# A change to a kernel

A Trainium2 kernel in raw Bass. Each change is traced through the code before it is run; then its result is given, and at the end why.

## The inputs

From the reference program:

~~~python
kernel_name = 'mk_gnn_preln_d4_gnn_r32_57c94d'
~~~

The reference program's inputs, by name, type and shape:

~~~text
x: float32 [3125, 64]
src: int32 [50000]
dst: int32 [50000]
edge_attr_16: float32 [50000, 16]
edge_attr_3: float32 [50000, 3]
edge_weight: float32 [50000]
L0_gnn_We: float32 [16, 64]
L0_gnn_be: float32 [64]
L0_gnn_W1: float32 [64, 64]
L0_gnn_b1: float32 [64]
L0_gnn_W2: float32 [64, 64]
L0_gnn_b2: float32 [64]
L2_gnn_W_node: float32 [3, 64, 64]
L2_gnn_W_e1: float32 [3, 3, 64]
L2_gnn_b_e1: float32 [3, 64]
L2_gnn_W_e2: float32 [3, 64, 64]
L2_gnn_b_e2: float32 [3, 64]
L2_gnn_Wa1: float32 [3, 131, 64]
L2_gnn_ba1: float32 [3, 64]
L2_gnn_Wa2: float32 [3, 64, 1]
L2_gnn_ba2: float32 [3, 1]
L2_gnn_bias: float32 [3, 64]
L2_gnn_ln_g: float32 [3, 64]
L2_gnn_ln_b: float32 [3, 64]
L3_gnn_W: float32 [64, 128]
L3_gnn_bn_gamma: float32 [64]
L3_gnn_bn_beta: float32 [64]
L3_gnn_bn_mean: float32 [64]
L3_gnn_bn_var: float32 [64]
~~~

## The kernel

This version passes the check below. Parts that the changes do not touch are left out, as marked.

~~~python
from contextlib import ExitStack
import concourse.bass as bass
from concourse import mybir
F32 = mybir.dt.float32
BF16 = mybir.dt.bfloat16
F16 = mybir.dt.float16
I16 = mybir.dt.int16
I32 = mybir.dt.int32
ALU = mybir.AluOpType
ACT = mybir.ActivationFunctionType
AX_X = mybir.AxisListType.X
N, E, D = 3125, 50000, 64
LO, HI = 125, 25
EP, EJ = 125, 400
DA, DB = 16, 3
T = 416
K = 4
U = 8
CH = 4
UC = U // CH
CT = K * UC
BODY = K * U
NB = T // BODY
assert NB * BODY == T and T >= E // 128 + HI
R = 4
STEPS, ALPHA = 10, 0.1
LAYERS = 3
LN_EPS = 1e-5
C = 24
C_ATT3, C_ONE, C_W, C_KEY, C_OTHER = DA, DA + DB, DA + DB + 1, DA + DB + 2, DA + DB + 3
C2, C2_KEY, C2_OTHER = 4, 0, 1
SG = 8
G2 = EJ // SG // 2
ROUND = 12582912.0
CB = 4
CG = -(-HI // CB)
CW = CB * LO
BINS = HI * CG
PER2 = 11
PER_U = (5, 6)
PER_BODY = PER2 * U // 2
STEPS_D = NB * PER_BODY
TABLE_W = 576
assert STEPS_D >= T - 1 + BINS - HI and STEPS_D <= TABLE_W and HI - (CG - 1) * CB == 1
EV = 2
EO = 4
DB0 = 6
NR = 8
GROUPS = (3, 3, 3, 3, 2, 3)
NG = len(GROUPS)
GROUP_AT = [NR + sum(GROUPS[:g]) for g in range(NG)]
assert NR + sum(GROUPS) == HI and GROUPS[-1] * CW <= HI * D
LATE_G = min(g for g in range(NG) if GROUP_AT[g] + GROUPS[g] > (CG - 2) * CB)
TURN_BANK = (6, 7, 5)
assert NR <= (CG - 2) * CB
GR, GC, GP = 4, EJ // 4, 32
CHUNKS = [4] + [8] * 12
CHUNK_AT = [sum(CHUNKS[:c]) for c in range(len(CHUNKS))]
NC_ = len(CHUNKS)
CR = max(CHUNKS)
assert sum(CHUNKS) == GC and GR * CHUNKS[0] == 2 * SG and CR * GR == 2 * 2 * SG
JR = 8
EP_L0, EP_L2, EP_L3 = 0, 1, 1 + LAYERS
AB, AP, MW = 7, 68, 96
assert (AB - 1) * AP + MW <= 512 and 4 * AB >= HI and AP > D
ACC_LAST = (HI - 1) // AB * 512 + (HI - 1) % AB * AP
QB = 4
NQ = -(-HI // QB)
def gnn_kernel(nc, x, src, dst, edge_attr_16, edge_attr_3, edge_weight,
# ... lines 70 to 72 left out
    with ExitStack() as ctx:
        def sb(name, shape, dt=F32):
            return ctx.enter_context(nc.sbuf_tensor(name, shape, dt))
        def sem(name):
            return ctx.enter_context(nc.semaphore(name))
        rows_dst = nc.dram_tensor("rows_dst", [128 * T, C], F32).ap()
        rows_src = nc.dram_tensor("rows_src", [128 * T, C2], F32).ap()
        dense = nc.dram_tensor("dense", [CG, 128, HI, CW], F32).ap()
        table = nc.dram_tensor("table", [N, D], F32).ap()
        table2 = nc.dram_tensor("table2", [N, 2 * D], F32).ap()
        pair_rows = nc.dram_tensor("pair_rows", [GR, GC, EP], F16).ap()
        dst_rows = nc.dram_tensor("dst_rows", [GR, GC, EP], F16).ap()
        steps_of = nc.dram_tensor("steps_of", [3, BINS + 1], F32).ap()
        starts = nc.dram_tensor("starts", [2, HI], F32).ap()
# ... lines 87 to 150 left out
        WORDS = 35700
# ... lines 152 to 168 left out
        TABLES = 4 * TABLE_W + BINS + 1
        KEEP_FROM = WORDS - TABLES - HI * (CG * CB)
        used[0] = KEEP_FROM
        assert KEEP_FROM % 4 == 0 and TABLE_W % 4 == 0 and PER_BODY % 4 == 0
        bank_of = carve([1, TABLE_W], I32)
        need = carve([1, TABLE_W], I32)
# ... lines 175 to 280 left out
        ps = ctx.enter_context(nc.psum_tensor("ps", [128, 8, 512], F32))
        flat = ps[:].rearrange("p b c -> p (b c)")
        def count_of(q):
            return min(QB, HI - q * QB)
        def projected_bank(q, side, width):
            return ps[0:LO, q % 3 * 2 + side, 0:QB // 2 * width].rearrange("p (j c) -> p j c", c=width)
        def projected(q, first, last, width):
            n = count_of(q)
            if n == 1:
                return ps[0:LO, q % 3 * 2, first:last].unsqueeze(1)
            return ps[0:LO, q % 3 * 2:q % 3 * 2 + 2, 0:QB // 2 * width].rearrange("p i (j c) -> p j i c", c=width)[:, :, :, first:last]
        def group_of(a, q, first=0, last=D):
            a = a[:, q * QB:q * QB + count_of(q), first:last]
            return a if count_of(q) == 1 else a.rearrange("p (j i) c -> p j i c", i=2)
        def over_group(a, q):
            return a.unsqueeze(1).to_broadcast([LO, 1, D]) if count_of(q) == 1 else a.unsqueeze(1).unsqueeze(1).to_broadcast([LO, QB // 2, 2, D])
        def turned_pairs(q):
            return ps[:, 6 + q % 2, 0:QB // 2 * 128].rearrange("p (j c) -> p j c", c=128)
        def groups_before(ph):
            return ph * NQ
        def hidden_half(side, n):
            return ps[side * D:(side + 1) * D, side, 0:n * 128].rearrange("p (j c) -> p j c", c=128)[:, :, 0:LO]
        def mlp_bank(q, side):
            return ps[0:LO, 2 + q % 2 * 2 + side, 0:QB // 2 * D].rearrange("p (j d) -> p j d", d=D)
        def mlp_out(q):
            if count_of(q) == 1:
                return ps[0:LO, 2 + q % 2 * 2, 0:D].unsqueeze(1)
            return ps[0:LO, 2 + q % 2 * 2:4 + q % 2 * 2, 0:QB // 2 * D].rearrange("p i (j d) -> p j i d", d=D)
        FB = HI // AB
        acc_full = ps[0:LO, 0:FB, 0:AB * AP].rearrange("p g (b c) -> p g b c", b=AB)
        acc_rest = ps[0:LO, FB, 0:(HI - FB * AB) * AP].rearrange("p (b c) -> p b c", c=AP)
        def in_full(a):
            return a[:, 0:FB * AB].rearrange("p (g b) d -> p g b d", g=FB)
        def in_rest(a):
            return a[:, FB * AB:HI]
        def lin(u):
            return ps[:, 4 + u % 2, 0:K * D].rearrange("p (k d) -> p k d", k=K)
        LT = 3 * D
        local_ps = ps[:, 4:6, 0:2 * LT].rearrange("p q (k s d) -> p q k s d", k=2, s=3)
        edge_ps = ps[:, 4:6, 2 * LT:2 * LT + 2 * D].rearrange("p q (k d) -> p q k d", k=2)
        def payT0(v_):
            return ps[0:K * C, 4 + v_ % 2, K * D:K * D + 128]
        def payT_ps(bank):
            return ps[0:K * C, bank, 0:128]
# ... lines 325 to 352 left out
        pay_in = [sem(f"pay_in{c}") for c in range(CH)]
        gathered = [sem(f"gathered{u}") for u in range(U)]
        slots_free = sem("slots_free")
        acc_done = sem("acc_done")
# ... lines 357 to 431 left out
        def layer_loads(l):
            a = [(wn[0:D, :], W_node[l]), (wn[D:128, :], W_node[l]), (wa1[:, 0, :], Wa1[l, D:2 * D]), (wa1[:, 1, :], Wa1[l, 0:D]),
                 (we2[0:D, 0:D], W_e2[l]), (we2[D:2 * D, D:2 * D], W_e2[l]),
                 (wa2r[:], Wa2[l].rearrange("c o -> (c o)").partition_broadcast(128)),
                 (ba2c[:], ba2[l].partition_broadcast(128)),
                 (be2r[:], b_e2[l].partition_broadcast(LO))]
            for k in range(K):
                q, f = k // 2, (k % 2) * D
                r, o = C * k + C_ATT3, C * k + C_ONE
                a += [(wz[r:r + DB, k, :], Wa1[l, 2 * D:2 * D + DB]), (wz[o:o + 1, k, :], ba1[l].unsqueeze(0)),
                      (wt[r:r + DB, q, f:f + D], W_e1[l]), (wt[o:o + 1, q, f:f + D], b_e1[l].unsqueeze(0))]
            return a
        LW = 9 + 4 * K
        def norm_loads(l):
            return [(biasr[:], bias2[l].partition_broadcast(LO)), (lngr[:], ln_g[l].partition_broadcast(LO)),
                    (lnbr[:], ln_b[l].partition_broadcast(LO))]
        def hold(eng, semaphore, value):
            eng.wait_ge(semaphore, value)
            eng.sem_inc(held, 1)
        def load_values(eng, at_, lowest, highest):
            _, values = nc.values_load_multi_w_load_instructions(
                at_, engines=(eng.engine,), min_val=lowest, max_val=highest, skip_runtime_bounds_check_because=
                "the tables are worked out from counts of edges, and every entry is within its bounds by construction")
            return values
        def load_counts(eng, at_, lowest, highest):
            _, values = nc.values_load_multi_w_load_instructions(at_, engines=(eng.engine,), min_val=lowest, max_val=highest)
            return values
        def first_step(u):
            return u // 2 * PER2 + u % 2 * PER_U[0]
        def fours(eng, tables):
            held_values = {}
            def fetch(i, u):
                lo_, hi_ = first_step(u) // 4, (first_step(u) + PER_U[u % 2] - 1) // 4
                for q in range(lo_, hi_ + 1):
                    if u == 0 or q > (first_step(u) - 1) // 4:
                        for name, (table_, lowest, highest) in tables.items():
                            values = load_values(eng, table_[0:1, bass.ds(i * PER_BODY + 4 * q, 4)], lowest, highest)
                            for k in range(4):
                                held_values[name, 4 * q + k] = values[k]
            return held_values, fetch
        def over_units(ops, turn):
            for u in range(U):
                turn(0, u, min(u, 2), True)
            with ops.Fori(1, NB - 1) as i:
                for u in range(U):
                    turn(i, u, 2, True)
            for u in range(U):
                turn(NB - 1, u, 2, u + 1 < U)
        def of(array, v):
            return array[:, v % R]
        block = ctx.enter_context(nc.Block())
        @block.sync
        def _(sp):
            sp.dma_start(key_i[:, 1, :], dst.rearrange("(p j) -> p j", p=EP)).then_inc(loaded0, 16)
            sp.dma_start(key_i[:, 0, :], src.rearrange("(p j) -> p j", p=EP)).then_inc(loaded0, 16)
            for to, frm in loads:
                sp.dma_start(to, frm).then_inc(loaded, 16)
            sp.dma_start(wgt, edge_weight.rearrange("(p j) -> p j", p=EP)).then_inc(at_loaded, 16)
            sp.wait_ge(keys_copied, 2)
            for s, to in enumerate((pair_rows, dst_rows)):
                sp.dma_start(to.rearrange("g r e -> r g e"),
                             turned_keys[:, s, :].rearrange("r (g e) -> r g e", g=GR)).then_inc(keys_out, 16)
            sp.wait_ge(keys_out, 16 * 2)
            def load_pairs(c):
                r0, n = CHUNK_AT[c], CHUNKS[c]
                sp.dma_start(pair_in[:, c % 2, :, 0:n * EP],
                             pair_rows[:, r0:r0 + n, :].rearrange("g r e -> g (r e)").partition_broadcast(EP)).then_inc(pair_loaded[c % 2], 16)
            def load_dsts(m):
                r0, n = CHUNK_AT[m % NC_], CHUNKS[m % NC_]
                for g in range(GR):
                    sp.dma_start(dst_in[GP * g:GP * (g + 1), m % 2, 0:n * EP],
                                 dst_rows[g, r0:r0 + n, :].rearrange("r e -> (r e)").partition_broadcast(GP)).then_inc(dst_loaded[m % 2], 16)
            for c in range(2):
                load_pairs(c)
                load_dsts(c)
            sp.wait_ge(consts, 2)
            by_part = rows_dst.rearrange("(p t) c -> p t c", p=128)
            for i in range(8):
                n = T // 8
                sp.dma_start(by_part[:, i * n:(i + 1) * n, :], fill).then_inc(filled, 16)
            sp.dma_start(at16, edge_attr_16.rearrange("(p j) c -> p j c", p=EP)).then_inc(at16_loaded, 16)
            sp.dma_start(at3, edge_attr_3.rearrange("(p j) c -> p j c", p=EP)).then_inc(at_loaded, 16)
            for c in range(2, NC_):
                sp.wait_ge(compared, GR * sum(CHUNKS[0:c - 1]))
                load_pairs(c)
                sp.wait_ge(oneT_ready, c - 1)
                load_dsts(c)
            for to, frm in block_loads:
                sp.dma_start(to, frm).then_inc(loaded, 16)
            for i in range(4):
                n = T // 4
                sp.dma_start(rows_src.rearrange("(p t) c -> p t c", p=128)[:, i * n:(i + 1) * n, :], fill2).then_inc(src_filled, 16)
            for m in range(NC_, 2 * NC_):
                sp.wait_ge(oneT_ready, m - 1)
                load_dsts(m)
            sp.wait_ge(starts_made, 1)
            for x in range(3):
                sp.dma_start(steps_of[x, 1:BINS + 1].rearrange("(d g) -> d g", d=HI), step_of_bin[:, x, :]).then_inc(starts_out, 16)
            for x in range(3):
                sp.dma_start(steps_of[x:x + 1, 0:1], zero).then_inc(starts_out, 16)
            sp.dma_start(starts[0].unsqueeze(1), d_start[0:HI, :]).then_inc(starts_out, 16)
            sp.dma_start(starts[1].unsqueeze(0), start_of[0:1, :]).then_inc(starts_out, 16)
            sp.wait_ge(starts_out, 16 * 8)
            for h, (b0, n) in enumerate(((0, LO), (LO, BINS - LO))):
                for x, first in enumerate((1, 1, 1, 0, 0)):
                    sp.dma_start(bin_col[0:n, 2 * x + h:2 * x + h + 1],
                                 steps_of[(0, 1, 2, 1, 2)[x], first + b0:first + b0 + n].unsqueeze(1)).then_inc(starts_in, 16)
            for x in range(2):
                sp.dma_start(start_col[0:HI, x:x + 1], starts[x].unsqueeze(1)).then_inc(starts_in, 16)
            sp.dma_start(bin_end_f[:, 0:BINS - 1], steps_of[0:1, 2:BINS + 1]).then_inc(starts_in, 16)
            def write_projected(to, frm, ph):
                for q in range(NQ):
                    sp.wait_ge(proj_read, groups_before(ph) + (q + 2))
                    bl = slice(q * QB, q * QB + count_of(q))
                    for p in (slice(0, 112), slice(112, LO)):
                        sp.dma_start(to[p, bl], frm[p, bl]).then_inc(table_in, 16)
            def write_table(to, frm, n):
                sp.wait_ge(node_ready, n + 1)
                for p in (slice(0, 112), slice(112, LO)):
                    sp.dma_start(to[p], frm[p]).then_inc(table_in, 16)
            def stream(ep, frm, to):
                view = frm.rearrange("(p t) c -> p t c", p=128)
                with sp.Fori(0, NB) as i:
                    m = ep * NB + i
                    for c in range(CH):
                        sp.wait_ge(slots_free, m * U + (c + 1) * UC)
                        sp.dma_start(to[:, c, :, :], view[:, bass.ds(i * BODY + c * CT, CT), :]).then_inc(pay_in[c], 16)
            table_sb = table.rearrange("(p h) d -> p h d", p=LO)
            table2_sb = table2.rearrange("(p h) d -> p h d", p=LO)
            write_table(table_sb, hs[:], EP_L0)
            for h in range(2):
                sp.wait_ge(scattered[h], 16 * SG * G2)
            sp.wait_ge(blk_ready, 1)
            quarter = T // 4
            for i in range(4):
                ts = slice(i * quarter, (i + 1) * quarter)
                sp.dma_start(all_rows[:, ts, :], by_part[:, ts, :]).then_inc(all_in, 16)
            stream(EP_L0, rows_dst, pay)
            sp.wait_ge(acc_done, 1)
            for g in range(EO):
                sp.wait_ge(ev_out[g], 16 * (1 + len(range(g, BINS, EO))))
            for c in range(CG - 1):
                sp.dma_start(kept[:, c], dense[c, :, 0:NR, :]).then_inc(kept_in, 16)
            sp.dma_start(kept_last, dense[CG - 1, :, :, 0:LO]).then_inc(kept_in, 16)
            sp.wait_ge(layer1_start, 1)
            with sp.Fori(0, STEPS) as s:
                with sp.Fori(0, CG - 1) as c:
                    for g in range(NG):
                        sp.wait_ge(slot_used, (s * (CG - 1) + c) * NG + (g + 1))
                        if g == NG - 1:
                            sp.wait_ge(last_slot_free, 1)
                        sp.dma_start(slots[g], dense[bass.ds(c, 1), :, GROUP_AT[g]:GROUP_AT[g] + GROUPS[g], :].rearrange(
                            "o p b w -> (o p) b w")).then_inc(slot_in[g], 16)
            for l in range(LAYERS):
                sp.wait_ge(acc_done, l + EP_L2)
                for to, frm in layer_loads(l):
                    sp.dma_start(to, frm).then_inc(layer_w, 16)
                sp.wait_ge(layer_w_free, l + 1)
                for to, frm in norm_loads(l):
                    sp.dma_start(to, frm).then_inc(norm_w, 16)
                write_projected(table2_sb, tab2, l + 1)
                stream(l + EP_L2, rows_dst, pay)
            write_projected(table_sb, t1[:], LAYERS + 1)
            for h in range(2):
                sp.wait_ge(scattered[h], 2 * 16 * SG * G2)
            stream(EP_L3, rows_src, pay2)
            sp.wait_ge(node_ready, EP_L3 + 2)
            sp.dma_start(out.rearrange("(p h) d -> p h d", p=LO), xs[:]).then_inc(out_done, 16)
            sp.wait_ge(out_done, 16)
        @block.gpsimd
        def _(pool):
            nc.gpsimd.iota(iota_row[:], [[1, 128]], base=0, channel_multiplier=0, allow_small_or_imprecise_dtypes=True)
            nc.gpsimd.iota(iota_p[:], [[0, 1]], base=0, channel_multiplier=1, allow_small_or_imprecise_dtypes=True)
            nc.gpsimd.iota(iota_t, [[1, TABLE_W]], base=0, channel_multiplier=0, allow_small_or_imprecise_dtypes=True)
            nc.gpsimd.iota(iota_d, [[0, GR], [1, GP]], base=0, channel_multiplier=0, allow_small_or_imprecise_dtypes=True)
            nc.gpsimd.iota(iota_g, [[1, GR], [0, GP]], base=0, channel_multiplier=0, allow_small_or_imprecise_dtypes=True)
            nc.gpsimd.memset(earlier[:, :, 0:1], 0.0)
            nc.gpsimd.memset(one_each[:], 1.0)
            nc.gpsimd.memset(all_d[:], 1.0)
            nc.gpsimd.memset(zero[:], 0.0)
            nc.gpsimd.memset(bin_col[:], 0.0)
            pool.drain()
            pool.sem_inc(consts, 1)
            nc.gpsimd.memset(stage[:, :, :, 0:C_ONE], 0.0)
            nc.gpsimd.memset(stage[:, :, :, C_ONE:C_ONE + 1], 1.0)
            nc.gpsimd.memset(stage[:, :, :, C_ONE + 1:C], 0.0)
            nc.gpsimd.memset(wl0[:], 0.0)
            nc.gpsimd.memset(wz[:], 0.0)
            nc.gpsimd.memset(wt[:], 0.0)
            nc.gpsimd.memset(we2[:], 0.0)
            nc.gpsimd.memset(floors[:, 0:LAYERS - 1], 0.0)
            nc.gpsimd.memset(floors[:, LAYERS - 1:LAYERS], -3.0e38)
            nc.gpsimd.memset(fill[:, :, 0:C_KEY], 0.0)
            nc.gpsimd.memset(fill[:, :, C_KEY:C_KEY + 1], -1.0)
            nc.gpsimd.memset(fill[:, :, C_KEY + 1:C], 0.0)
            nc.gpsimd.memset(fill2[:, :, C2_KEY:C2_KEY + 1], -1.0)
            nc.gpsimd.memset(fill2[:, :, C2_KEY + 1:C2], 0.0)
            pool.drain()
            pool.sem_inc(consts, 1)
            def scatter(n, to, copies, places, width, other=None):
                def prepare(i, h, wait):
                    js = bass.ds((i * 2 + h) * SG, SG)
                    if wait:
                        hold(pool, scattered[h], (i + n * G2) * (16 * SG))
                    for lo_c, hi_c, part in copies:
                        if hi_c is None and lo_c == other:
                            nc.gpsimd.tensor_copy(stage[:, h, :, lo_c].bitcast(I32), part[:, js])
                        elif hi_c is None:
                            nc.gpsimd.tensor_copy(stage[:, h, :, lo_c], part[:, js])
                        else:
                            nc.gpsimd.tensor_copy(stage[:, h, :, lo_c:hi_c], part[:, js, 0:hi_c - lo_c])
                    nc.gpsimd.tensor_copy(stage_at[:, h, :], places[:, js]).then_inc(staged, 1)
                def send(h, columns):
                    for j in columns:
                        nc.gpsimd.indirect_dma_start(
                            to, bass.IndirectOffsetOnAxis(ap=stage_at[:, h, j:j + 1], axis=0),
                            stage[:, h, j, 0:width], None).then_inc(scattered[h], 16)
                def two_groups(i, first, last):
                    for h in range(2):
                        hold(pool, staged, (i + n * G2) * 2 + (h + 1))
                        send(h, range(SG // 2))
                        if h == 0:
                            prepare(i, 1, not first)
                        elif not last:
                            prepare(i + 1, 0, True)
                        send(h, range(SG // 2, SG))
                prepare(0, 0, n > 0)
                two_groups(0, n == 0, False)
                with pool.Fori(1, G2 - 1) as i:
                    two_groups(i, False, False)
                two_groups(G2 - 1, False, True)
            def scatter_dst():
                for q in range(2 * G2):
                    h, j0 = q % 2, q * SG
                    pool.wait_ge(staged, q + 1)
                    pool.wait_ge(placed, next(c for c in range(NC_) if j0 + SG <= GR * (CHUNK_AT[c] + CHUNKS[c])) + 1)
                    for j in range(SG):
                        nc.gpsimd.indirect_dma_start(
                            rows_dst, bass.IndirectOffsetOnAxis(ap=pos_dst[:, j0 + j:j0 + j + 1], axis=0),
                            stage[:, h, j, :], None).then_inc(scattered[h], 16)
            def gather(ep, p, c_other, frm, width):
                hold(pool, table_in, 32 * (NQ * ep + 1))
                with pool.Fori(0, NB) as i:
                    m = ep * NB + i
                    for c in range(CH):
                        pool.wait_ge(pay_in[c], 16 * (m + 1))
                        hold(pool, slots_free, m * U + (c + 1) * UC)
                        for u in range(c * U // CH, (c + 1) * U // CH):
                            for k in range(K):
                                j = (u * K + k) % CT
                                nc.gpsimd.indirect_dma_start(
                                    rows[:, u, k, 0:width], None, frm,
                                    bass.IndirectOffsetOnAxis(ap=p[:, c, j, c_other:c_other + 1].bitcast(I32), axis=0)).then_inc(gathered[u], 16)
            pool.wait_ge(filled, 16 * 8)
            scatter_dst()
            gather(EP_L0, pay, C_OTHER, table, D)
            pool.wait_ge(src_filled, 16 * 4)
            pool.wait_ge(made_rows, 1)
            pool.wait_ge(placed, 2 * NC_)
            scatter(1, rows_src, [(C2_KEY, None, lo_src[:]), (C2_OTHER, None, dst_f[:])], pos_src[:], C2, C2_OTHER)
            for l in range(LAYERS):
                gather(l + EP_L2, pay, C_OTHER, table2, 2 * D)
            gather(EP_L3, pay2, C2_OTHER, table, D)
        @block.vector
        def _(v):
            done = [0]
            def link(ins):
                done[0] += 1
                ins.then_inc(dve_step, 1)
                v.wait_ge(dve_step, done[0])
            def steps(loop, count, index):
                start, n = done[0], [0]
                def link_in(ins):
                    n[0] += 1
                    ins.then_inc(dve_step, 1)
                    v.wait_ge(dve_step, index * count + (start + n[0]))
                return link_in
            def over_d(a):
                return a.unsqueeze(2).to_broadcast([LO, HI, D])
            def over_hi(a):
                return a.unsqueeze(1).to_broadcast([LO, HI, D])
            sqrts = [0]
            def layer_norm(link, frm, to, tmp, n):
                link(nc.vector.tensor_reduce(mean[:], frm, AX_X, ALU.add))
                link(nc.vector.tensor_scalar(mean[:], mean[:], 1.0 / D, None, ALU.mult))
                link(nc.vector.tensor_tensor(to, frm, over_d(mean[:]), ALU.subtract))
                link(nc.vector.tensor_tensor(tmp, to, to, ALU.mult))
                link(nc.vector.tensor_reduce(var[:], tmp, AX_X, ALU.add))
                nc.vector.tensor_scalar(var[:], var[:], 1.0 / D, LN_EPS, ALU.mult, ALU.add).then_inc(sqrt_in, 1)
                v.wait_ge(sqrt_out, n + 1)
                link(nc.vector.reciprocal(rstd[:], rstd[:]))
                link(nc.vector.tensor_tensor(to, to, over_d(rstd[:]), ALU.mult))
            LN_LINKS = 7
            v.sem_inc(proj_read, 1)
            v.sem_inc(layer_w_free, 1)
            v.sem_inc(turned_read, 1)
            v.wait_ge(consts, 1)
            nc.vector.memset(ones_b[:], 1.0)
            nc.vector.memset(zeros[:], 0.0)
            nc.vector.memset(zeros_b[:], 0.0)
            nc.vector.tensor_copy(iota_row_b[:], iota_row[:])
            nc.vector.tensor_copy(iota_col_h[:], iota_t[:, 0:CW])
            nc.vector.tensor_scalar(ident_b[:], iota_row[:], iota_p[:, 0:1], None, ALU.is_equal)
            nc.vector.tensor_scalar(tri, iota_row[0:EP, 0:EP], iota_p[0:EP, 0:1], None, ALU.is_lt)
            link(nc.vector.tensor_scalar(ident[:], iota_row[:], iota_p[:, 0:1], None, ALU.is_equal))
            v.sem_inc(dve_consts, 1)
            v.wait_ge(loaded0, 16 * 2)
            link(nc.vector.tensor_copy(key, key_i))
            link(nc.vector.tensor_scalar(ta, key, 1.0 / HI, -0.48, ALU.mult, ALU.add))
            link(nc.vector.tensor_scalar(ta, ta, ROUND, None, ALU.add))
            link(nc.vector.tensor_scalar(lo, ta, -ROUND, None, ALU.add))
            link(nc.vector.scalar_tensor_tensor(hi, lo, -float(HI), key, ALU.mult, ALU.add))
            v.sem_inc(lo_ready, 1)
            nc.vector.tensor_copy(hib, hi)
            link(nc.vector.scalar_tensor_tensor(pair, hi[:, 1, :], float(HI), hi[:, 0, :], ALU.mult, ALU.add))
            v.sem_inc(keys_ready, 1)
            for q in range(4):
                js = slice(q * GC, (q + 1) * GC)
                if q >= 2:
                    v.wait_ge(counted, (GC * (q - 1) + 20 * GR - 1) // (20 * GR))
                nc.vector.tensor_tensor(dst_one[:, q % 2], hib[:, 1, js].unsqueeze(2).to_broadcast([EP, GC, GP]),
                                        iota_row_b[0:EP, 0:GP].unsqueeze(1).to_broadcast([EP, GC, GP]), ALU.is_equal)
                nc.vector.tensor_tensor(src_one[:, js, :], hib[:, 0, js].unsqueeze(2).to_broadcast([EP, GC, HI]),
                                        iota_row_b[0:EP, 0:HI].unsqueeze(1).to_broadcast([EP, GC, HI]),
                                        ALU.is_equal).then_inc(ones_made, 1)
            link(nc.vector.tensor_scalar(g_of[:], iota_p[:], 1.0 / GP, -(0.5 - 0.5 / GP), ALU.mult, ALU.add))
            link(nc.vector.tensor_scalar(g_of[:], g_of[:], ROUND, None, ALU.add))
            link(nc.vector.tensor_scalar(g_of[:], g_of[:], -ROUND, None, ALU.add))
            link(nc.vector.scalar_tensor_tensor(p32[:], g_of[:], -float(GP), iota_p[:], ALU.mult, ALU.add))
            nc.vector.tensor_scalar(same_d, iota_d, p32[:, 0:1], None, ALU.is_equal)
            link(nc.vector.tensor_scalar(d_before, iota_d[0:HI, :], p32[0:HI, 0:1], None, ALU.is_gt))
            link(nc.vector.scalar_tensor_tensor(earlier_g, iota_g, g_of[:, 0:1], same_d, ALU.is_gt, ALU.mult))
            done_tiles = [0]
            def compare(upto):
                for j in range(done_tiles[0], upto):
                    r, g = divmod(j, GR)
                    c = next(x for x in range(NC_) if r < CHUNK_AT[x] + CHUNKS[x])
                    if r == CHUNK_AT[c] and g == 0:
                        v.wait_ge(pair_loaded[c % 2], 16 * (c // 2 + 1))
                    if j % (JR // 2) == 0 and j >= JR:
                        v.wait_ge(compared, j - JR // 2)
                    at = (r - CHUNK_AT[c]) * EP
                    nc.vector.scalar_tensor_tensor(junk[:, j % JR, :], pair_in[:, c % 2, g, at:at + EP], pair[:, j:j + 1], tri,
                                                   ALU.is_equal, ALU.mult, accum_out=in_tile[:, j:j + 1]).then_inc(compared, 1)
                done_tiles[0] = max(done_tiles[0], upto)
            def whole_tiles(to, count):
                link(nc.vector.tensor_scalar(to, count, 1.0 / 128, 0.5 - 1.0 / 256, ALU.mult, ALU.add))
                link(nc.vector.tensor_scalar(to, to, ROUND, None, ALU.add))
                link(nc.vector.tensor_scalar(to, to, -ROUND, 1.0, ALU.add, ALU.max))
            compare(GR * CHUNKS[0])
            v.wait_ge(counts_out, GC // 20)
            flat_earlier = earlier.rearrange("p s r -> p (s r)")
            link(nc.vector.tensor_tensor_scan(flat_earlier, ones_b[:, 0:1].to_broadcast([128, HI * (GC + 1)]), flat_earlier, 0.0,
                                              ALU.mult, ALU.add))
            nc.vector.tensor_tensor(here, earlier[:, :, GC], earlier[:, :, 0], ALU.subtract).then_inc(here_ready, 1)
            compare(GR * CHUNKS[0] + 8)
            v.wait_ge(summed, 1)
            s7 = ps[:, 7, :]
            nc.vector.tensor_tensor(below, s7[:, HI:2 * HI], earlier[:, :, 0], ALU.subtract)
            link(nc.vector.tensor_copy(total, s7[:, 0:HI]))
            link(nc.vector.tensor_reduce(row_end, total, AX_X, ALU.add))
            whole_tiles(row_tiles, row_end)
            v.sem_inc(here_ready, 1)
            link(nc.vector.tensor_tensor_scan(ends[:, 1, :], one_each, total, 0.0, ALU.mult, ALU.add))
            link(nc.vector.tensor_tensor(base[:, 0, :], ends[:, 1, :], total, ALU.subtract))
            compare(GR * CHUNKS[0] + 16)
            v.wait_ge(summed, 2)
            nc.vector.tensor_copy(col_sums, s7[:, 2 * HI:4 * HI].rearrange("p (x s) -> p x s", x=2))
            link(nc.vector.tensor_copy(d_start, s7[:, 4 * HI:4 * HI + 1]))
            link(nc.vector.tensor_scalar(row_end_128, d_start, 128.0, None, ALU.mult))
            link(nc.vector.tensor_copy(bin_from, base[0:HI, 0, 0::CB]))
            link(nc.vector.scalar_tensor_tensor(base[:, 0, :], base[:, 0, :], row_end_128[:, 0:1], below, ALU.add, ALU.add))
            def look_up(m):
                c = m % NC_
                r0, n = CHUNK_AT[c], CHUNKS[c]
                if m >= 2:
                    v.wait_ge(looked_up, m - 1)
                v.wait_ge(dst_loaded[m % 2], 16 * GR * (m // 2 + 1))
                nc.vector.tensor_scalar(dst_oneT[:, m % 2, 0:n * EP], dst_in[:, m % 2, 0:n * EP], p32[:, 0:1], None,
                                        ALU.is_equal).then_inc(oneT_ready, 1)
                nc.vector.tensor_tensor(looked[:, m % 2, :, 0:n], earlier[:, :, r0:r0 + n],
                                        base[:, m // NC_, :].unsqueeze(2).to_broadcast([128, HI, n]), ALU.add).then_inc(looked_ready, 1)
            def place(order, to):
                look_up(order * NC_)
                for c in range(NC_):
                    m = order * NC_ + c
                    r0, n = CHUNK_AT[c], CHUNKS[c]
                    if order == 0:
                        compare(GR * (r0 + n))
                        v.wait_ge(compared, GR * (r0 + n))
                    if c + 1 < NC_:
                        look_up(m + 1)
                    js = slice(GR * r0, GR * (r0 + n))
                    v.wait_ge(looked_up, m + 1)
                    found = ps[0:EP, m % 2 * GR:(m % 2 + 1) * GR, 0:n * HI].rearrange("p g (r s) -> p g r s", r=n)
                    mine = src_one[:, js, :].rearrange("p (r g) s -> p g r s", g=GR)
                    kept_ = prod[:, 0:GR * n, :].rearrange("p (g r) s -> p g r s", g=GR)
                    pos_c, tq = pos[:, js], ta[:, 0, js]
                    for g in range(GR):
                        ins = nc.vector.tensor_tensor(kept_[:, g], found[:, g], mine[:, g], ALU.mult)
                    link(ins)
                    link(nc.vector.tensor_reduce(pos_c.rearrange("p (r g) -> p g r", g=GR), kept_, AX_X, ALU.add))
                    link(nc.vector.tensor_tensor(pos_c, pos_c, in_tile[:, js], ALU.add))
                    link(nc.vector.tensor_scalar(tq, pos_c, 1.0 / 128, -(0.5 - 1.0 / 256), ALU.mult, ALU.add))
                    link(nc.vector.tensor_scalar(tq, tq, ROUND, None, ALU.add))
                    link(nc.vector.tensor_scalar(tq, tq, -ROUND, None, ALU.add))
                    link(nc.vector.scalar_tensor_tensor(pos_c, tq, -128.0, pos_c, ALU.mult, ALU.add))
                    nc.vector.scalar_tensor_tensor(to[:, js], pos_c, float(T), tq, ALU.mult, ALU.add).then_inc(placed, 1)
            place(0, pos_dst)
            whole_tiles(tiles, col_sums[:, 0, :])
            link(nc.vector.tensor_tensor_scan(ends[:, 0, :], one_each, tiles, 0.0, ALU.mult, ALU.add))
            link(nc.vector.tensor_tensor(start_of, ends[:, 0, :], tiles, ALU.subtract))
            link(nc.vector.scalar_tensor_tensor(base[:, 1, :], start_of, 128.0, col_sums[:, 1, :], ALU.mult, ALU.add))
            link(nc.vector.tensor_tensor(base[:, 1, :], base[:, 1, :], below, ALU.add))
            place(1, pos_src[:])
            v.wait_ge(loaded, 16 * (len(loads) + len(block_loads)))
            layer_norm(link, xs[:], t1[:], t2[:], 0)
            nc.vector.tensor_scalar(hs[:], t1[:], 0.0, None, ALU.max).then_inc(node_ready, 1)
            link(nc.vector.tensor_tensor(xs[:], xs[:], over_hi(b2r[:]), ALU.add))
            nc.vector.tensor_scalar(bnc[:, 1:2], bnc[:, 1:2], LN_EPS, None, ALU.add)
            nc.vector.tensor_scalar(bnr[:, 3, :], bnr[:, 3, :], LN_EPS, None, ALU.add).then_inc(bn_var_ready, 1)
            v.wait_ge(bn_root_ready, 1)
            link(nc.vector.reciprocal(bnc[:, 1:2], bnc[:, 1:2]))
            link(nc.vector.reciprocal(bnr[:, 3, :], bnr[:, 3, :]))
            link(nc.vector.tensor_tensor(bnc[:, 0:1], bnc[:, 0:1], bnc[:, 1:2], ALU.mult))
            link(nc.vector.tensor_tensor(bnr[:, 0, :], bnr[:, 0, :], bnr[:, 3, :], ALU.mult))
            link(nc.vector.tensor_tensor(bnr[:, 2, :], bnr[:, 2, :], bnr[:, 0, :], ALU.mult))
            link(nc.vector.tensor_tensor(bnr[:, 1, :], bnr[:, 1, :], bnr[:, 2, :], ALU.subtract))
            link(nc.vector.tensor_tensor(w3d[:, 0], w3s[:, 0:D].unsqueeze(1).to_broadcast([D, 2, D]),
                                         w3s[:, D:2 * D].unsqueeze(1).to_broadcast([D, 2, D]), ALU.subtract))
            link(nc.vector.tensor_scalar(w3d[:, 0], w3d[:, 0], bnc[:, 0:1], None, ALU.mult))
            nc.vector.tensor_scalar(w3d[:, 1], w3s[:, D:2 * D].unsqueeze(1).to_broadcast([D, 2, D]), bnc[:, 0:1], None,
                                    ALU.mult).then_inc(w3_ready, 1)
            v.wait_ge(w3_turned, 1)
            link(nc.vector.tensor_copy(w3T[:], ps[:, 7, 0:2 * D]))
            def down(to, frm):
                link(nc.vector.tensor_scalar(to, frm, 1.0 / 128, -(0.5 - 1.0 / 256), ALU.mult, ALU.add))
                link(nc.vector.tensor_scalar(to, to, ROUND, None, ALU.add))
                link(nc.vector.tensor_scalar(to, to, -ROUND, None, ALU.add))
            nc.vector.tensor_scalar(bin_to[:, 0:CG - 1], bin_from[:, 1:CG], -1.0, None, ALU.add)
            nc.vector.tensor_scalar(last_tile, row_tiles[0:HI, :], -1.0, None, ALU.add)
            link(nc.vector.tensor_scalar(bin_to[:, CG - 1:CG], row_end[0:HI, :], -1.0, None, ALU.add))
            down(bin_from, bin_from)
            down(bin_to, bin_to)
            link(nc.vector.tensor_scalar(bin_from, bin_from, last_tile[:, 0:1], None, ALU.min))
            link(nc.vector.tensor_tensor(bin_to, bin_to, bin_from, ALU.max))
            link(nc.vector.tensor_tensor(bin_steps, bin_to, bin_from, ALU.subtract))
            link(nc.vector.tensor_scalar(bin_steps, bin_steps, 1.0, None, ALU.add))
            nc.vector.tensor_tensor_scan(bin_incl, one_each[0:HI, 0:CG], bin_steps, 0.0, ALU.mult, ALU.add).then_inc(here_ready, 1)
            v.wait_ge(here_ready, 3)
# ... lines 882 to 895 left out
            def step_sums(x):
                return ps[0:1, 2 * x:2 * x + 2, 0:TABLE_W // 2]
# ... lines 898 to 970 left out
            def by_two(a):
                return a.rearrange("p (q k) d -> p q k d", q=2)
            def add_local_rows(m, v_, n1, edge):
                v.wait_ge(lin_ready, m * U + (v_ + 1))
                v.wait_ge(gathered[v_ % U], 16 * K * (m + 1))
                to, at_ = (1, D) if edge else (0, 0)
                sums = by_two(of(s1, v_)[:, to])
                nc.vector.tensor_tensor(sums, local_ps[:, :, :, 0], by_two(rows[:, v_ % U, :, at_:at_ + D]), ALU.add).then_inc(add_a, 1)
                if edge:
                    nc.vector.tensor_tensor(by_two(of(s1, v_)[:, 0]), edge_ps, by_two(rows[:, v_ % U, :, 0:D]), ALU.add)
                v.wait_ge(add_a, n1 + 1)
                nc.vector.tensor_tensor(sums, sums, local_ps[:, :, :, 1], ALU.add).then_inc(add_b, 1)
                v.wait_ge(add_b, n1 + 1)
                nc.vector.tensor_tensor(sums, sums, local_ps[:, :, :, 2], ALU.add).then_inc(sum_ready, 1)
            v.wait_ge(pay_in[0], 16)
            link(nc.vector.memset(msg, 0.0))
            def turn_keys(i, v_):
                v.wait_ge(tr_ready, i * U + (v_ + 1))
                nc.vector.tensor_copy(of(payT, v_), payT0(v_)).then_inc(payT_ready, 1)
# ... lines 990 to 1016 left out
            def take_turned(q):
                n = count_of(q)
                rows_ = slice(0, min(n, 2) * D)
                pairs_ = slice(0, (n + 1) // 2)
                v.wait_ge(stT_done, q + 1)
                if q >= 2:
                    v.wait_ge(mlp_done, q - 1)
                nc.vector.tensor_copy(hTs[rows_, q % 2, pairs_, 0:LO], turned_pairs(q)[rows_, pairs_, 0:LO]).then_inc(hT_ready, 1)
# ... lines 1025 to 1048 left out
            def next_h(n, bank, first, count, h, h_next):
                bl = bass.ds(first, count)
                sums = ps[0:LO, bank, 0:count * 2 * D].rearrange("p (k c) -> p k c", k=count)
                v.wait_ge(turned, n + 3)
                nc.vector.tensor_tensor(t2[:, bl, :], h[:, bl, :], sums[:, :, 0:D], ALU.add).then_inc(dve_step, 1)
                v.wait_ge(dve_step, n * 2 + (start + 1))
                nc.vector.tensor_tensor(t2[:, bl, :], t2[:, bl, :], sums[:, :, D:2 * D], ALU.add).then_inc(turned_read, 1)
                v.wait_ge(turned_read, n + 2)
                nc.vector.tensor_tensor(kept_sums[:, 0:count, :], t2[:, bl, :], keep[:, bl].unsqueeze(2).to_broadcast([LO, count, D]),
                                        ALU.mult).then_inc(dve_step, 1)
                v.wait_ge(dve_step, n * 2 + (start + 2))
                nc.vector.tensor_tensor(h_next[:, bl, :], kept_sums[:, 0:count, :], fs[:, bl, :], ALU.add).then_inc(h_ready, 1)
# ... lines 1061 to 1073 left out
            COUNT = 9 + LN_LINKS
            for l in range(LAYERS):
                ln = [0]
                lstart = done[0]
                def lk(ins):
                    ln[0] += 1
                    ins.then_inc(dve_step, 1)
                    v.wait_ge(dve_step, l * COUNT + (lstart + ln[0]))
                v.wait_ge(layer_w, 16 * LW * (l + 1))
                lk(nc.vector.tensor_copy(floor[:], floors[:, bass.ds(l, 1)]))
                v.sem_inc(hs_ready, 1)
                hold(v, table_in, 32 * (NQ * l + 1))
                for q in range(NQ):
                    v.wait_ge(proj_done, groups_before(l + 1) + (q + 2))
# ... lines 1088 to 1098 left out
                def message(m, v_, n1):
                    v.wait_ge(att_ready, n1 + 1)
                    nc.vector.tensor_tensor(of(msg, v_)[:, :, 0:D], of(s1, v_)[:, 0], of(att, v_).unsqueeze(2).to_broadcast([128, K, D]),
                                            ALU.mult).then_inc(msg_ready, 1)
# ... lines 1103 to 1118 left out
                message((l + EP_L2) * NB + (NB - 1), U - 1, l * (NB * U) + (NB * U - 1))
                hold(v, norm_w, 16 * 3 * (l + 1))
                v.wait_ge(acc_done, l + EP_L2 + 1)
                nc.vector.tensor_tensor(in_full(t1), acc_full[:, :, :, 0:D],
# ... lines 1123 to 1149 left out
            def turn3(i, u, before, more):
                m = i + EP_L3 * NB
                if before == 0:
                    one_hots(m, u, pay2, C2_KEY, False, True)
                if more:
                    one_hots(m, u + 1, pay2, C2_KEY, False, True)
                add_local_rows(m, u, (i + LAYERS * NB) * U + u, False)
# ... lines 1157 to 1161 left out
        def _(a):
            def root(to, frm, n):
                a.wait_ge(sqrt_in, n + 1)
                nc.scalar.activation(to, frm, ACT.Sqrt).then_inc(sqrt_out, 1)
# ... lines 1166 to 1179 left out
            def stage_rows(q):
                h, js = q % 2, slice(q * SG, (q + 1) * SG)
                if q >= 2:
                    a.wait_ge(scattered[h], q // 2 * (16 * SG))
                nc.scalar.copy(stage[:, h, :, 0:DA], at16[:, js, :])
                nc.scalar.copy(stage[:, h, :, C_ATT3:C_ATT3 + DB], at3[:, js, :])
                nc.scalar.copy(stage[:, h, :, C_W], wgt[:, js])
                nc.scalar.copy(stage[:, h, :, C_KEY], lo[:, 1, js])
                nc.scalar.copy(stage[:, h, :, C_OTHER].bitcast(I32), key_i[:, 0, js]).then_inc(staged, 1)
# ... lines 1189 to 1199 left out
            def evict(d, c, at_col, q, g, end):
# ... lines 1201 to 1203 left out
                a.wait_ge(ev_out[slot], c * (16 * CB * CG // EO) + 16 * (q // EO + 1))
                hold(a, built, end)
                for r in range(blocks):
                    ins = nc.scalar.activation(ev[:, slot, r * LO:(r + 1) * LO], ps[:, bank, r * LO:(r + 1) * LO], ACT.Copy,
# ... lines 1208 to 1213 left out
            def ends_of(d):
                return load_counts(a, bin_end[0:1, bass.ds(d * CG, CG)], PER2 + 1, PER2 + STEPS_D)
# ... lines 1216 to 1224 left out
            def payload(m, v_, bank):
                a.wait_ge(slots_free, m * U + (v_ + U - R + 1))
                a.wait_ge(tr_ready, m * U + (v_ + 1))
                nc.scalar.copy(of(payT, v_), payT_ps(bank)).then_inc(payT_ready, 1)
            def take_turned(ph):
                for q in range(NQ):
                    n = count_of(q)
                    rows_ = slice(0, min(n, 2) * D)
                    pairs_ = slice(0, (n + 1) // 2)
                    a.wait_ge(stT_done, groups_before(ph) + (q + 1))
                    a.wait_ge(proj_done, groups_before(ph) + q)
                    nc.scalar.copy(hTs[rows_, q % 2, pairs_, 0:LO], turned_pairs(q)[rows_, pairs_, 0:LO]).then_inc(hT_ready, 1)
# ... lines 1237 to 1247 left out
            def take(n, to, frm):
                a.wait_ge(turned, n + 1)
                nc.scalar.copy(to, frm).then_inc(oT_ready, 1)
# ... lines 1251 to 1268 left out
                    def prepare(v_):
                        payload(m, v_, 6)
                        n1 = (l * NB + i) * U + v_
                        a.wait_ge(hid_done, n1 + 1)
                        nc.scalar.activation(of(hid, v_), hid_ps, ACT.Relu).then_inc(hid_ready, 1)
                        a.wait_ge(ohT_done, n1 + 1)
                        nc.scalar.copy(of(ohT, v_), ohT_ps).then_inc(ohT_ready, 1)
# ... lines 1276 to 1287 left out
            def turn3(i, u, before, more):
                m = i + EP_L3 * NB
                def prepare(v_):
                    a.wait_ge(slots_free, m * U + (v_ + U - R + 1))
                    a.wait_ge(ohT_done, (i + LAYERS * NB) * U + (v_ + 1))
                    nc.scalar.copy(of(ohT, v_), ohT_ps).then_inc(ohT_ready, 1)
                if before == 0:
                    prepare(u)
                if more:
                    prepare(u + 1)
                a.wait_ge(sum_ready, m * U + (u + 1))
                nc.scalar.activation(of(msg, u)[:, :, 0:D], of(s1, u)[:, 0], ACT.Silu).then_inc(msg_ready, 1)
            over_units(a, turn3)
        @block.tensor
        def _(pe):
            def mm(to, lhsT, rhs, start=True, stop=True):
                return nc.tensor.matmul(to, lhsT, rhs, start=start, stop=stop, skip_group_check=True)
# ... lines 1305 to 1358 left out
            def load4(at_, lowest, highest):
                return load_values(pe, at_, lowest, highest)
            step_at, fetch_steps = fours(pe, {"bank": (bank_of, DB0 * 512, (DB0 + EV - 1) * 512), "need": (need, 1, BINS)})
            at_least_one = pe.alloc_register("at_least_one")
            def dense_steps(i, u):
# ... lines 1364 to 1366 left out
                for k in range(PER_U[u % 2]):
                    slot = (first + k) % PER2
                    pe.reg_alu(at_least_one, step_at["need", first + k], 1, ALU.max)
                    hold(pe, bank_free, at_least_one)
                    pe.wait_ge(op_ready, i * PER_BODY + (first + k + 1))
                    for part in range(3):
# ... lines 1373 to 1376 left out
            def clear(ep):
                if not (isinstance(ep, int) and ep == 0):
                    pe.wait_ge(acc_read, ep)
                for b in range(FB + 1):
                    ins = mm(ps[:, b, :], zeros_b[:, 0:128], zeros_b[:], stop=False)
                return ins
            def finish_pass():
                mm(ps[:, FB, :], zeros_b[:, 0:128], zeros_b[:], start=False).then_inc(acc_done, 1)
            def load_unit(table_, side, i, v_, highest):
                return load4(table_[0:1, side, bass.ds(i * BODY + v_ * K, K)], 0, highest)
            def turn_payload(m, v_, to):
                c = v_ % U // UC
                if v_ % UC == 0:
                    pe.wait_ge(pay_in[c], 16 * (m + (v_ // U + 1)))
                j = v_ * K % CT
                nc.tensor.transpose(to, pay[:, c, j:j + K, :].rearrange("p k c -> p (k c)"), ident[:]).then_inc(tr_ready, 1)
            def sum_up(i, m, v_, side):
                offs = load_unit(acc_at, side, i, v_, ACC_LAST)
                pe.wait_ge(oh_ready, m * U + (v_ + 1))
                pe.wait_ge(msg_ready, m * U + (v_ + 1))
                for k in range(K):
                    ins = mm(flat[:, bass.ds(offs[k], MW)], of(oh, v_)[:, k, :], of(msg, v_)[:, k, :], start=False, stop=False)
                ins.then_inc(slots_free, 1)
            clear(0).then_inc(slots_free, U)
            def turn0(i, u, before, more):
# ... lines 1402 to 1408 left out
                mm(ps[:, 4 + u % 2, 0:K * D], of(payT, u), wl0[:].rearrange("p k d -> p (k d)"))
                pe.wait_ge(gathered[u], 16 * K * (i + 1))
                mm(lin(u), ident[:], rows[:, u, :, 0:D], start=False).then_inc(lin_ready, 1)
                if before == 2:
# ... lines 1413 to 1419 left out
            def turn_pairs(q):
                for j in range((count_of(q) + 1) // 2):
                    n = min(2, count_of(q) - 2 * j)
                    b0 = q * QB + 2 * j
                    ins = nc.tensor.transpose(turned_pairs(q)[0:n * D, j, 0:LO],
                                              hs[:, b0:b0 + n, :].rearrange("p i d -> p (i d)"), ident[0:LO, 0:LO])
                ins.then_inc(stT_done, 1)
            def second_product(q):
                pe.wait_ge(uT_ready, q + 1)
                if q >= 2:
                    pe.wait_ge(proj_read, q)
                for k in range(count_of(q)):
                    half = slice(k % 2 * D, (k % 2 + 1) * D)
                    ins = mm(mlp_bank(q, k % 2)[:, k // 2, :], uTs[half, q % 2, k // 2, 0:LO], w2s[half, :])
                ins.then_inc(proj_done, 1)
# ... lines 1435 to 1453 left out
            def times(bank, h, b, bin_, width, half, first, last):
                return mm(ps[half * D:(half + 1) * D, bank, 0:width], h[:, b, :], bin_, start=first, stop=last)
            def turn(n, bank, frm, count):
                pe.wait_ge(oT_ready, n + 1)
                pe.wait_ge(turned_read, n)
                for k in range(count):
                    ins = nc.tensor.transpose(ps[0:LO, bank, k * 128:(k + 1) * 128], frm[:, k * LO:(k + 1) * LO], ident[:])
                ins.then_inc(turned, 1)
            for s in range(STEPS):
                h = (hs, hs2)[s % 2]
                for c in range(CG - 1):
                    if c == 0:
                        pe.wait_ge(h_ready, (s + 1) * CG - 2)
                    for g in range(NG):
                        if c == 0 and g == LATE_G:
                            pe.wait_ge(h_ready, (s + 1) * CG)
                        pe.wait_ge(slot_in[g], (s * (CG - 1) + c + 1) * 16)
# ... lines 1471 to 1476 left out
                        ins.then_inc(slot_used, 1)
                        if g == 0 and c == 0 and s:
                            turn(s * CG - 1, TURN_BANK[2], oT_last, 1)
                        if g == 1 and c:
                            turn(s * CG + c - 1, TURN_BANK[(c - 1) % 2], oT[:, (c - 1) % 2, :], CB)
                for b in range(HI):
# ... lines 1483 to 1488 left out
            def project(ph, w, width):
                turn_pairs(0)
                turn_pairs(1)
                for q in range(NQ):
                    hold(pe, hT_ready, groups_before(ph) + (q + 1))
                    if q + 2 < NQ:
                        turn_pairs(q + 2)
                    hold(pe, proj_read, groups_before(ph) + (q - 1))
                    for k in range(count_of(q)):
                        half = slice(k % 2 * D, (k % 2 + 1) * D)
                        ins = mm(projected_bank(q, k % 2, width)[:, k // 2, :], hTs[half, q % 2, k // 2, 0:LO], w[half, 0:width])
                    ins.then_inc(proj_done, 1)
            def turn_one_hots(m, v_):
                pe.wait_ge(oh_ready, m * U + (v_ + 1))
                for k in range(K):
                    ins = nc.tensor.transpose(ohT_ps[:, k, :], of(ohb, v_)[:, k, :], ident_b[:])
                ins.then_inc(ohT_done, 1)
            def add_local(v_, offs):
                table_rows = local_b.rearrange("p h s d -> p (h s d)")
                for k in range(K):
                    ins = mm(ps[:, 4 + k // 2, k % 2 * LT:(k % 2 + 1) * LT], ohT[0:LO, v_ % R, k, :],
                             table_rows[:, bass.ds(offs[k], LT)], start=k % 2 == 0)
                return ins
            for l in range(LAYERS):
                hold(pe, layer_w, 16 * LW * (l + 1))
                nc.tensor.transpose(ps[0:D, 7, 0:2 * D], wn[:], ident[:]).then_inc(w_mm, 1)
                hold(pe, w_prep, 2 * l + 1)
                mm(ps[:, 7, 128:128 + 2 * D], wnT[:].rearrange("p i d -> p (i d)"), wa1[:].rearrange("p s d -> p (s d)")).then_inc(w_mm, 1)
                hold(pe, w_prep, 2 * l + 2)
                hold(pe, hs_ready, l + 2)
                project(l + 1, wcat, 3 * D)
                hold(pe, proj_read, groups_before(l + 2) + 1)
                clear(l + EP_L2)
                hold(pe, local_ready, l + 1)
                def turn2(i, u, before, more):
                    m = (l + EP_L2) * NB + i
                    n1 = (l * NB + i) * U + u
                    def hidden(v_):
                        pe.wait_ge(payT_ready, m * U + (v_ + 1))
                        for q in range(K // 2):
                            ins = mm(hid_ps[:, q, :], wt[:, q, :], of(payT, v_))
                        ins.then_inc(hid_done, 1)
                        turn_one_hots(m, v_)
# ... lines 1532 to 1558 left out
            def turn3(i, u, before, more):
                m = i + EP_L3 * NB
                offs = load_unit(tab_at, 0, i, u, (HI - 1) * LT)
                if before == 0:
                    turn_one_hots(m, u)
                pe.wait_ge(ohT_ready, (i + LAYERS * NB) * U + (u + 1))
                pe.wait_ge(sum_ready, m * U + u)
                add_local(u, offs).then_inc(lin_ready, 1)
                if more:
                    turn_one_hots(m, u + 1)
                if before == 2:
                    sum_up(i, m, u - 2, 0)
# ... lines 1571 to 1574 left out
_INS = ['x', 'src', 'dst', 'edge_attr_16', 'edge_attr_3', 'edge_weight',
# ... lines 1576 to 1579 left out
_OUTS = [((N, D), 'float32')]
def kernel(**inputs):
# ... lines 1582 to 1587 left out
    for name in _INS:
        a = _np.ascontiguousarray(inputs[name])
        arrays[f"in_{name}_dram"] = a
        args.append(nc.dram_tensor(f"in_{name}_dram", a.shape, _mybir.dt.from_np(a.dtype), kind="ExternalInput").ap())
    for i, (shape, dtype) in enumerate(_OUTS):
        dt = _mybir.dt.from_np(_np.dtype(dtype))
        args.append(nc.dram_tensor(f"out_{i}_dram", shape, dt, kind="ExternalOutput").ap())
# ... lines 1595 to 1599 left out
~~~

## The check

Each version is built for the chip and then run in the instruction-level simulator with its race detector on. The run must end, and the outputs must be finite and agree with the reference within bounds. A version can fail by a data race, a semaphore race, a deadlock, NaN or inf, wrong values, a read of memory that it has not written, or a refusal by the build. The simulator fills memory that was never written with NaN and refuses most reads of bytes that still belong to an earlier tile.

## Change 1, to the kernel above

~~~diff
--- before.py
+++ after.py
@@ -678,6 +678,8 @@
                         hold(pool, slots_free, m * U + (c + 1) * UC)
                         for u in range(c * U // CH, (c + 1) * U // CH):
                             for k in range(K):
+                                if u and k % 2 == 0:
+                                    hold(pool, gathered[u - 1], 16 * (K * m + (k + 2)))
                                 j = (u * K + k) % CT
                                 nc.gpsimd.indirect_dma_start(
                                     rows[:, u, k, 0:width], None, frm,
~~~

### Trace

1. The diff has one hunk, in `gather` on the gpsimd queue. Before the gathers of k = 0 and k = 2 of every unit u ≥ 1, it adds `hold(pool, gathered[u - 1], 16 * (K * m + (k + 2)))`. It touches `gathered[0..6]` as new waits and `held` as extra increments. The indirect DMAs, `rows`, `pay`, shapes and indices stay the same.

2. Values. K = 4, U = 8, CH = 4, UC = 2, BODY = 32, NB = 416/32 = 13. `m = ep * NB + i` runs 0..64 over the five passes. Each unit issues four gathers, each with `.then_inc(gathered[u], 16)`, so `gathered[u]` stands at 64·m before trip m and 64·(m+1) after it.

3. First trip, m = 0, u = 0: the guard `if u` skips it, and four gathers go out on `gathered[0]`. At u = 1, k = 0 the wait is `gathered[0] >= 32`. At u = 1, k = 2 it is `gathered[0] >= 64`. Middle trip, m = 30, u = 5: the waits are `gathered[4] >= 1952` and `>= 1984`, starting from 1920. Last trip, m = 64, u = 7: `gathered[6] >= 4128` and `>= 4160`, starting from 4096.

4. Can the queue stop for ever? The wait on `gathered[u - 1]` stands after all four gathers of unit u-1 in program order, because the u loop is outside the k loop. The highest value asked, 64·(m+1), is exactly what those four deliver. Across chunks, u = 2 waits on `gathered[1]`, issued in chunk 0 before `hold(pool, slots_free, ...)` of chunk 1. No wait needs a later pool instruction, so a cycle does not form.

5. Are the operands legal? `gathered` has U semaphores and u-1 lies in 0..6. The value is affine in the loop counter through `m`, like `16 * (m + 1)` in the lines above it. `hold` adds `eng.sem_inc(held, 1)`. No printed line waits on `held`, so the extra counts shift no printed threshold.

6. Is the k = 2 wait well defined? It asks for 16·4·(m+1), the full sum of everything issued on `gathered[u-1]` up to then. The next trip's gathers on that semaphore come later on this same queue. Every increment is needed, so this wait is met in one way only.

7. Is the k = 0 wait well defined? It asks for 64·m + 32 while four gathers are out on `gathered[u-1]`, contributing 64. Does anything order those four among themselves? Inside unit u-1 the only added holds are on `gathered[u-2]`; for u-1 = 0 there are none. Each gather has its own destination `rows[:, u, k, 0:width]` and no wait on its predecessor's completion.

8. Could the common gpsimd queue provide the order? The Trainium skill's DMA page says that DMAs through one queue are not ordered in completion. It also says that an SWDGE transfer raises its semaphore by +1 from each of 16 engines that finish independently, and that two DMAs in flight on one semaphore can fill a partial count for each other. So 32 may come from gathers 0 and 1, from 2 and 3, or from pieces of all four. The threshold is met by different increments.

9. Does the surrounding code rely on such partial waits anywhere? `pay_in[c]` carries one DMA per trip. `scattered[h]` is waited at multiples of 16·SG, with all eight of the half issued and no more. `pair_loaded[c % 2]` is split by slot, and `dst_loaded[m % 2]` is waited at whole sets of GR. The consumers of `gathered[u]` wait for `16 * K * (m + 1)`. Printed DMA waits ask for whole sets; the new k = 0 wait is the exception.

10. Does the ambiguity damage data? The new wait guards nothing. `rows[:, u]` still becomes free through `slots_free`, and the readers still wait for the full 64·(m+1) on every unit. Values and memory ordering are unchanged, so B, E, F and G have no printed cause.

11. Ranking: the ambiguous wait appears on the first trip of the EP_L0 gather, at u = 1, k = 0, with `gathered[0] >= 32` against four unordered +16 DMAs. It does not depend on the schedule, since all four precede it on the queue with no completion wait between. No deadlock or build refusal comes before it. The forecast is a semaphore race reported at that wait.

Verdict before the run: it fails with a semaphore race (chance of passing: 10 in 100).

### Result

The version failed with a semaphore race.

~~~text
SemaphoreRace: Pool (I-2166) waits for semaphore $132 gathered0 >= 32, which can be met by Pool (I-2149) (incremented it to 16), Pool (I-2152) (incremented it to 32) and also by Pool (I-2155) (incremented it to 48), Pool (I-2158) (incremented it to 64): on hardware the wait may pass after either.
~~~

## Trying a fix

Step 8 found this fault: Pool I-2166 is the hold before k = 0 of unit 1, asking gathered0 >= 32, while I-2149, I-2152, I-2155 and I-2158 are the four unordered gathers of unit 0. It must count all four, 64.

~~~diff
--- before.py
+++ after.py
@@ -680,5 +680,5 @@
                             for k in range(K):
                                 if u and k % 2 == 0:
-                                    hold(pool, gathered[u - 1], 16 * (K * m + (k + 2)))
+                                    hold(pool, gathered[u - 1], 16 * K * (m + 1))
                                 j = (u * K + k) % CT
                                 nc.gpsimd.indirect_dma_start(
~~~

Both holds now ask for 64·(m+1), the whole sum of unit u-1, issued earlier on the same queue; the next trip's increments come after the wait. At most four gathers of neighbouring units remain in flight, as before. The k = 2 hold becomes redundant but harmless. No cycle forms, since the gathers complete unaided. The extra increments of held, with its declaration unprinted, are a small remaining risk. Chance of passing: 93 in 100.

The patched version passed the check.

The pass confirms that the full count is met in one way and that neither hold stops the queue; no chip was run. The patch cures the race, but no gather of unit u now overlaps one of unit u-1, and the k = 2 hold adds no order. "At most four gathers of neighbouring units" is false: u = 0 has no hold, so unit 7's four and the next trip's unit 0's four can be in flight together.

## Why change 1 failed

A threshold below what unordered DMAs have already been issued to deliver identifies no particular ones of them. The Trainium skill's DMA page gives the ground: being on one queue does not by itself order two DMAs in completion when no completion wait stands between them. Before the change, the printed lines waited on `gathered` only for whole sets.

In the failing version a chip would likely still compute the same values (not run). The early wait guards no bytes: reuse of `rows` is still held by `slots_free`, and the printed readers still wait for `16 * K * (m + 1)`. What differs from run to run is only which gathers have landed when the wait passes.

The trace in hindsight. The forecast was right. Steps 7 and 8 decided it, and the message confirms the place and threshold that step 11 named. Recounted: NB = 13, m runs 0 to 64, m = 30 gives 1952 and 1984, m = 64 gives 4128 and 4160; all hold. The pass of the patched version, which asks for the full count at k = 0 and at k = 2, settles for the check step 6 (full count, one way to meet it) and step 4 (no deadlock from waiting on the unit before). Step 10, that no data is endangered, rests on the printed lines; no run of the failing version shows it.

To carry over. When a wait is added on a semaphore that several DMAs of one queue raise with no completion wait between them, compare its threshold with the total issued on that semaphore up to that point: a value that counts only some of those DMAs names no particular ones, while the full total names them all, as long as any later increment is ordered after the wait or after the increments that it counts.
